# A change to a kernel

A Trainium2 kernel in raw Bass. Each change is traced through the code before it is run; then its result is given, and at the end why.

## The kernel

This version passes the check below. Parts that the changes do not touch are left out, as marked.

~~~python
from contextlib import ExitStack
import concourse.bass as bass
import concourse.mybir as mybir
P = 128
F = 128
# ... lines 6 to 11 stand in the diff
HALF = 16
BODY = 2 * HALF
CW = 7
ACW = F + 2
SQSLOTS = 4
PSLOTS = 4
PASSES = 5
# ... lines 19 to 23 left out
class Steps:
    def __init__(self, eng, sem, start, per_round):
        self.eng, self.sem, self.start, self.n, self.per_round = eng, sem, start, 0, per_round
    def __call__(self, ins):
        self.n += 1
        ins.then_inc(self.sem, 1)
        self.eng.wait_ge(self.sem, self.start + self.n)
    def end(self):
        assert self.n == self.per_round, self.n
def gnn_kernel(nc, x, src, dst, edge_weight, node_vec1, L0_W1, L0_b1, L0_W2, L0_b2, L1_W, L1_b, L2_W, L2_b,
               Wf, bf, f_gamma, f_beta, Wg, bg, g_gamma, g_beta, n_gamma, n_beta, out):
    f32, i32, i16, u16 = mybir.dt.float32, mybir.dt.int32, mybir.dt.int16, mybir.dt.uint16
    ALU, ACT, AX = mybir.AluOpType, mybir.ActivationFunctionType, mybir.AxisListType
    DVE, PE = mybir.EngineType.DVE, mybir.EngineType.PE
    N, E = x.shape[0], src.shape[0]
# ... lines 39 to 41 left out
    NW = -(-N // P)
    NT = -(-E // P)
    ROUNDS = -(-(NT + NW) // BODY)
    NI = ROUNDS * BODY
    HALVES = 2 * ROUNDS
    TROWS = NI - NW
# ... lines 48 to 55 stand in the diff
    IG = NI // P
    TB = -(-TILES // P)
# ... lines 58 to 64 stand in the diff
    ETAIL = E - (NT - 1) * P
    FAR = 1 << 20
    CC = CW * F
    SCW = F + 1
    ctx = ExitStack()
    with ctx:
        def sb(name, shape, dt=f32):
            return ctx.enter_context(nc.sbuf_tensor(name, shape, dt))
        def sem(name):
            return ctx.enter_context(nc.semaphore(name))
# ... lines 75 to 81 stand in the diff
        ptable = dram("ptable", [NPAD, ACW])
        zrows = dram("zrows", [HALVES, P, HALF * F])
        dl_rows = dram("dl_rows", [NTAB, P])
# ... lines 85 to 99 stand in the diff
        iota_col = sb("iota_col", [P, P])
        iota_row = sb("iota_row", [P, 1])
        node_id = sb("node_id", [P, NW + 1])
        is_node = sb("is_node", [P, NW])
        no_edges = sb("no_edges", [P, NW])
        dinv = sb("dinv", [P, NW])
        dinv2 = sb("dinv2", [P, NW])
        node_w = sb("node_w", [P, NW])
        w1 = sb("w1", [P, HID])
        w2 = sb("w2", [P, HM, F])
        w_l1 = sb("w_l1", [P, F])
# ... lines 111 to 124 stand in the diff
        small = sb("small", [P, 14, NW + 1])
        stats = sb("stats", [P, CW, 6])
        mv = sb("mv", [P, 2, CW, 2])
# ... lines 128 to 135 stand in the diff
        s_tick = sem("tick")
        def dyn(ap, start, n):
            return ap[:, bass.ds(start, n)]
        def windows(ap, w, n=1):
            return ap[:, bass.ds(w, n), 0:F]
        def node_rows(tab, c):
# ... lines 142 to 163 left out
            straight(range(begin + 2 * rounds, n + lag))
        def after(eng, *waits):
            for s, v in waits:
                if not (isinstance(v, int) and v <= 0):
                    eng.wait_ge(s, v)
# ... lines 169 to 177 stand in the diff
            "last_wide", "last_kept", "setup_dve", "rooted", "setup_pe", "weights_copied"))
        s_cmp, s_idx, s_conv, s_low, s_in, s_ptr, s_item = (sem(n) for n in (
            "tiles_before", "tile_numbers", "tile_dst_float", "edges_before", "edges_before_summed", "row_pointers", "item_tiles"))
        s_tabs, s_tabt, s_tabk, s_win, s_act = (sem(n) for n in (
            "item_numbers", "item_numbers_transposed", "item_numbers_kept", "item_numbers_in", "setup_act"))
# ... lines 183 to 193 stand in the diff
        wload = work[:, 0, 0:2 * F].rearrange("p (a f) -> p a f", a=2)
        shift = work[:, 1, 0:P]
        wrap = work[:, 1, P:2 * P]
        first = work[:, 1, 2 * P:3 * P]
        pads = work[:, 1, 3 * P:5 * P]
        tile_cnt, row_ptr, bound, item_id, item_w, item_w128, wplus1 = (small[:, k, :] for k in range(7))
        tile_idx = small[:, 7, 0:2 * CW].bitcast(i32)
        in_tile = small[:, 8, 0:2 * CW]
        item_t = small[:, 9, 0:IG].bitcast(i32)
        TABS = 3 * IG + RG
        field_at, need_at = (small[:, 10, TABS + k * IG:TABS + (k + 1) * IG] for k in range(2))
        bound_tab = sb("bound_tab", [1, GROUPS], u16)
        win_at, slot_at, ready_at = (small[:, 10, k * IG:(k + 1) * IG] for k in range(3))
        release_at = small[:, 10, 3 * IG:TABS]
        tile_f = small[:, 7, 2 * CW:2 * CW + IG]
# ... lines 209 to 216 stand in the diff
        no_dst = work[0:BODY, 0, 2 * F:3 * F]
        found = ring_flat[:, 0:2 * CC].rearrange("p (b k f) -> p b k f", b=2, f=F)
        found_i = found.bitcast(i32)
        LASTS = E // P
        lower = work[:, 2:4, :].rearrange("p b (k f) -> p b k f", f=F)
        got = [ring[:, 2 * h:2 * h + 2, 0:P] for h in range(2)]
# ... lines 223 to 227 left out
        with nc.Block() as block:
            @block.gpsimd
            def _(pool):
# ... lines 231 to 234 left out
                nc.gpsimd.memset(pads.bitcast(i32)[:, P:2 * P], FAR).then_inc(s_pad, 1)
                nc.gpsimd.memset(xs[:, NW - 1, :], 0.0).then_inc(s_pad, 1)
                nc.gpsimd.memset(node_w[:], 0.0).then_inc(s_pad, 1)
# ... lines 238 to 252 left out
                nc.gpsimd.iota(wplus1[:, 0:NW], [[1, NW]], base=1, channel_multiplier=0, **kw).then_inc(s_const, 1)
# ... lines 254 to 256 left out
                pool.wait_ge(s_rows, 4 * 16)
                def find(c, h, _):
                    gate(pool, (s_idx, c + 1))
                    for k in range(CW):
                        pool.indirect_dma_start(
                            out=found_i[:, h, k, :], out_offset=None, in_=dst_rows,
                            in_offset=bass.IndirectOffsetOnAxis(ap=tile_idx[:, h * CW + k:h * CW + k + 1], axis=0),
# ... lines 264 to 266 left out
                def get(g, h, _):
                    gate(pool, (s_item, g + 1))
                    for k, rows_of in enumerate((dst_rows, ew_rows)):
                        o = got[h][:, k, :]
                        pool.indirect_dma_start(
                            out=o.bitcast(i32) if k == 0 else o, out_offset=None, in_=rows_of,
                            in_offset=bass.IndirectOffsetOnAxis(ap=tcol[:, h:h + 1], axis=0)).then_inc(got_in[k][h], 16)
                skewed(pool, (0, get), n=IG)
            @block.sync
            def _(sp):
                sp.wait_ge(s_pad, 3)
                full = (NT - 1) * P
                sp.dma_start(last_i[:, 0:LASTS], dst[0:LASTS * P].rearrange("(t e) -> t e", e=P)[:, P - 1:P].rearrange("t o -> o t")).then_inc(s_last, 16)
                for rows_of, a, pad, s_copied in ((dst_rows, dst, pads.bitcast(i32)[:, P:2 * P], s_rows),
                                                  (ew_rows, edge_weight, pads[:, 0:P], s_wrows)):
                    sp.dma_start(rows_of[0:NT - 1, :], a[0:full].rearrange("(t e) -> t e", e=P)).then_inc(s_copied, 16)
                    sp.dma_start(rows_of[NT - 1:NT, 0:ETAIL], a[full:E].rearrange("(t e) -> t e", t=1)).then_inc(s_copied, 16)
                    if ETAIL < P:
                        sp.dma_start(rows_of[NT - 1:NT, ETAIL:P], pad[0:1, ETAIL:P]).then_inc(s_copied, 16)
                    else:
                        sp.dma_start(rows_of[NT:NT + 1, :], pad[0:1, :]).then_inc(s_copied, 16)
                    sp.dma_start(rows_of[NT:TROWS, :], pad[0:TROWS - NT, :]).then_inc(s_copied, 16)
                main = (TB - 1) * P
                sp.dma_start(src_i[:, 0:TB - 1, :], src[0:main * P].rearrange("(b t e) -> t b e", t=P, e=P)).then_inc(s_src, 16)
                if NT - 1 > main:
                    sp.dma_start(src_i[0:NT - 1 - main, TB - 1, :], src[main * P:full].rearrange("(t e) -> t e", e=P)).then_inc(s_src, 16)
                else:
                    sp.sem_inc(s_src, 16)
                sp.dma_start(src_i[NT - 1 - main:NT - main, TB - 1, 0:ETAIL], src[full:E].rearrange("(t e) -> t e", t=1)).then_inc(s_src, 16)
                sp.wait_ge(s_tabk, 1)
# ... lines 297 to 303 stand in the diff
                    gate(sp, (s_dlrow, g + 1))
                    sp.dma_start(dl_rows[bass.ds(g * P, P), :], dl_row[h]).then_inc(s_dlout[h], 16)
                skewed(sp, (0, store_dl), n=IG)
                sp.wait_ge(s_win, 6 * 16)
                for h in range(2):
                    sp.wait_ge(s_dlout[h], 16 * ((IG + 1 - h) // 2))
            @block.scalar
            def _(act):
                act.wait_ge(s_pad, 3)
# ... lines 313 to 328 left out
                for to, of in loads:
                    act.dma_start(to, of).then_inc(s_weights, 16)
                act.wait_ge(s_rows, 4 * 16)
                act.dma_start(xs[:, 0:NW - 1, :], x[0:(NW - 1) * P, :].rearrange("(w p) f -> p w f", p=P)).then_inc(s_x, 16)
                act.dma_start(xs[0:TAIL, NW - 1, :], x[(NW - 1) * P:N, :]).then_inc(s_x, 16)
                act.wait_ge(s_weights, 16 * len(loads))
                act.wait_ge(s_src, 48)
                nc.scalar.copy(src_f, src_i).then_inc(s_srcf, 1)
                for k, b in enumerate(range(0, TB, 4)):
# ... lines 338 to 345 stand in the diff
                def convert(c, h, c2):
                    gate(act, (found_in[h], 16 * CW * c2 + 16 * CW))
                    nc.scalar.copy(found[:, h], found_i[:, h]).then_inc(s_conv, 1)
                skewed(act, (0, convert))
                act.wait_ge(s_dve, SEARCHED + 3)
# ... lines 351 to 355 left out
                for k, of in enumerate((ready_t, need_t)):
                    last_of = of.rearrange("g (a b i) -> g a b i", b=HALF // BLOCK, i=BLOCK)[:, :, :, BLOCK - 1]
                    last = nc.scalar.copy(plan_t[:, :, HALF + k::2], last_of)
                last.then_inc(s_tabk, 1)
                def keep_weights(g, h, _):
                    gate(act, (s_tr, g + 1))
# ... lines 362 to 368 stand in the diff
                nc.vector.memset(ew_tab[:, NI:NTAB], 0.0)
                nc.vector.memset(no_dst, -1.0).then_inc(s_added, PSLOTS)
                dve.wait_ge(s_last, 16)
                nc.vector.tensor_copy(last_f, last_i).then_inc(s_lastc, 1)
                for c in range(0, TROWS, 512):
# ... lines 374 to 378 left out
                dve.wait_ge(s_const, 1)
                nc.vector.tensor_scalar(is_node[:], node_id[:, 0:NW], float(N), None, ALU.is_lt)
                def count_tiles(c, h, _):
                    for k in range(CW):
                        w = c * CW + k
                        gate(dve, (s_cmp, w - 1))
                        nc.vector.tensor_scalar(junk16[(h * CW + k) % 2], last_b, dyn(node_id, w, 1), 0.0, ALU.is_lt, ALU.add,
                                                accum_out=dyn(tile_cnt, w, 1)).then_inc(s_cmp, 1)
                    gate(dve, (s_cmp, c * CW + CW))
                    nc.vector.tensor_scalar(tile_idx[:, h * CW:(h + 1) * CW], dyn(tile_cnt, c * CW, CW), 0.0, None, ALU.add).then_inc(s_idx, 1)
                def count_edges(c, h, _):
                    dve.wait_ge(s_conv, c + 1)
                    nc.vector.tensor_tensor(lower[:, h], found[:, h],
                                            dyn(node_id, c * CW, CW).unsqueeze(2).to_broadcast([P, CW, F]), ALU.is_lt).then_inc(s_low, 1)
                    dve.wait_ge(s_low, c + 1)
                    nc.vector.tensor_reduce(in_tile[:, h * CW:(h + 1) * CW], lower[:, h], AX.X, ALU.add).then_inc(s_in, 1)
                    dve.wait_ge(s_in, c + 1)
                    nc.vector.scalar_tensor_tensor(dyn(row_ptr, c * CW, CW), dyn(tile_cnt, c * CW, CW), float(P),
                                                   in_tile[:, h * CW:(h + 1) * CW], ALU.mult, ALU.add).then_inc(s_ptr, 1)
# ... lines 398 to 404 left out
                nc.vector.tensor_scalar(no_edges[:], deg, 0.0, None, ALU.is_equal)
                step(nc.vector.tensor_scalar(deg, deg, 1.0, None, ALU.add))
                step(nc.vector.tensor_tensor(bound[:, 0:NW], bank[5][:, 0:NW], wplus1[:, 0:NW], ALU.add))
                step(nc.vector.tensor_tensor(le, bound[:, 0:NW].unsqueeze(1).to_broadcast([P, IG, NW]),
                                             item_id[:, 0:IG].unsqueeze(2).to_broadcast([P, IG, NW]), ALU.is_le))
                step(nc.vector.tensor_reduce(item_w[:, 0:IG], le, AX.X, ALU.add))
# ... lines 411 to 423 stand in the diff
                nc.vector.memset(bound_tab[:, GROUPS - 1:GROUPS], NI)
                step(nc.vector.tensor_tensor(le_g, bank[5][:, 0:NW - 1].unsqueeze(1).to_broadcast([P, RG, NW - 1]),
                                             tile_last.unsqueeze(2).to_broadcast([P, RG, NW - 1]), ALU.is_le))
                step(nc.vector.tensor_reduce(release_at, le_g, AX.X, ALU.add))
                step(nc.vector.scalar_tensor_tensor(release_at, release_at, 2.0, tile_last, ALU.add, ALU.add))
                nc.vector.tensor_scalar(release_at, release_at, float(NI), None, ALU.min).then_inc(s_tabs, 1)
                step.end()
                def keep_dl(g, h, _):
                    gate(dve, (s_tr, g + 1))
                    nc.vector.tensor_scalar(dyn(dl_tab, g * P, P), bank[1][:, 0:P], 0.0, None, ALU.add).then_inc(s_dlkept, 1)
# ... lines 434 to 438 left out
                def stage_tiles(g, h, _):
                    after(dve, (s_tr, g - 1))
                    nc.vector.tensor_scalar(tcol[:, h:h + 1], dyn(item_t, g, 1), 0, None, ALU.add).then_inc(s_item, 1)
# ... lines 442 to 446 left out
            def _(pe):
                pe.wait_ge(s_const, 1)
                pe.wait_ge(s_lastc, 1)
                for c in range(0, TROWS, 512):
                    n = min(512, TROWS - c)
                    nc.tensor.matmul(bank[c // 512][:, 0:n], ones[0:1, :], last_f[:, c:c + n], start=True, stop=True).then_inc(s_lastb, 1)
                pe.wait_ge(s_weights, 16 * 17)
                nc.tensor.transpose(bank[6][:, 0:F], wload[:, 0, :], ident[:])
                nc.tensor.transpose(bank[6][:, F:2 * F], wload[:, 1, :], ident[:]).then_inc(s_pe, 1)
                pe.wait_ge(s_srcf, 1)
                for k, b in enumerate(range(0, TB, 4)):
                    if k > 0:
                        pe.wait_ge(s_srck, k)
                    for j in range(min(4, TB - b)):
                        last = nc.tensor.transpose(bank[7][:, j * P:(j + 1) * P], src_f[:, b + j, :], ident[:])
                    last.then_inc(s_srct, 1)
# ... lines 463 to 482 left out
        class LayerNorm:
            s_stats, s_mv, s_root, s_inv, s_r, s_rb, s_relu = (sem(f"norm_{k}") for k in (
# ... lines 485 to 496 left out
            def root(self, act, c, h):
                act.wait_ge(self.s_mv, self.base + c + 1)
                nc.scalar.activation(self.std[h], mv[:, h, :, 1], ACT.Sqrt, bias=eps_ln[:]).then_inc(self.s_root, 1)
            def factors(self, dve, c, h):
# ... lines 501 to 505 left out
                nc.vector.tensor_tensor(r, r, dyn(self.scale, c * CW, CW), ALU.mult).then_inc(self.s_r, 1)
                dve.wait_ge(self.s_r, self.base + c + 1)
                nc.vector.scalar_tensor_tensor(b, mv[:, h, :, 0], -1.0, r, ALU.mult, ALU.mult).then_inc(self.s_rb, 1)
            def relu(self, act, c, h):
                gate(act, (self.s_rb, self.base + c + 1))
                for k in range(CW):
                    last = nc.scalar.activation(self.to(c, h, k), one_window(xs, c * CW + k), ACT.Relu,
                                                bias=self.b[h][:, k:k + 1], scale=self.r[h][:, k:k + 1])
# ... lines 514 to 532 left out
            last.then_inc(s_lin, 1)
        s_stored = sem("table_stored")
        s_stored_of = [sem(f"table_stored{h}") for h in range(2)]
        def store_tables(sp, before, ready):
            with sp.Fori(0, CHUNKS) as c:
# ... lines 538 to 580 stand in the diff
                skip_runtime_bounds_check_because="the tables hold numbers of windows, slots and items")
            return vals
        def item_windows(eng, q):
            return table_values(eng, WIN, q * HALF, HALF, NW * ACW)
# ... lines 585 to 666 stand in the diff
            @block.vector
            def _(dve):
                nc.vector.tensor_tensor(deg_r, dinv[:], is_node[:], ALU.mult).then_inc(s_mask, 1)
                dve.wait_ge(s_mask, 1)
                def variance(c, h, _):
                    dve.sem_inc(s_tick, 1)
# ... lines 673 to 677 left out
            @block.gpsimd
            def _(pool):
                pool.wait_ge(s_b2, 48)
                with pool.Fori(0, CHUNKS) as c:
                    gate(pool, ln.done(c))
# ... lines 683 to 690 stand in the diff
                sp.wait_ge(s_b2, 48)
        pass_over_edges(0, weighted=False, count_weights=True)
        s_v, s_y, s_tr, s_kept, s_hid, s_h1, s_lin, s_rows, s_root = (sem(n) for n in (
            "mlp_steps", "mlp_scaled", "mlp_transposed", "mlp_kept", "mlp_hidden", "mlp_relu", "mlp_out", "mlp_rows",
            "mlp_root"))
        HC = CC // 2
        y, y_t, h1 = buffers[0:2], buffers[2:4], (buffers[4:6], buffers[6:8])
        with nc.Block() as block:
            @block.gpsimd
            def _(pool):
                def scale(c, h, _):
                    gate(pool, (s_tr, c - 1))
                    nc.gpsimd.tensor_tensor(chunk(y[h]), windows(acc, c * CW, CW), over_f(dyn(dinv, c * CW, CW)), ALU.mult).then_inc(s_y, 1)
                skewed(pool, (0, scale))
            @block.vector
            def _(dve):
# ... lines 707 to 713 left out
                with dve.Fori(0, CHUNKS) as c:
# ... lines 715 to 718 left out
                    last.then_inc(s_rows, 1)
# ... lines 720 to 759 left out
        pass_over_edges(1, weighted=False, count_weights=False)
        s_y, s_x, s_tot, s_zero = (sem(n) for n in ("l1_scaled", "l1_x", "l1_total", "l1_zero"))
# ... lines 762 to 816 left out
        pass_over_edges(2, weighted=False, count_weights=False)
        s_y, s_sq, s_sum, s_norm, s_max, s_rn, s_tr, s_kept, s_lin, s_x, s_mask = (sem(n) for n in (
# ... lines 819 to 882 left out
        pass_over_edges(3, weighted=True, count_weights=False)
        s_y, s_tr, s_kept, s_lin, s_x, s_htr, s_hkept, s_proj, s_kept1, s_kept2, s_added_h = (sem(n) for n in (
# ... lines 885 to 897 left out
        with nc.Block() as block:
# ... lines 899 to 908 left out
            def _(dve):
                def keep_projections(c, h, c2):
# ... lines 911 to 916 left out
                    nc.vector.tensor_scalar(acc[:, bass.ds(c * CW, CW), F], scores[:, :, 1], 0.0, None, ALU.add).then_inc(s_kept2, 1)
                def add_linear(c, h, _):
# ... lines 919 to 922 left out
                    last.then_inc(s_x, 1)
# ... lines 924 to 949 left out
            def _(act):
# ... lines 951 to 959 left out
                def keep_projections(c, h, c2):
# ... lines 961 to 965 left out
                    nc.scalar.copy(pstage[h][:, :, SCW], dyn(node_w, c * CW, CW)).then_inc(s_kept1, 1)
                skewed(act, (2, lambda c, h, _: ln.root(act, c, h)), (0, keep), (3, keep_h), (2, relu), (4, keep_projections))
            @block.sync
            def _(sp):
                def store(c, h, _):
                    gate(sp, (s_kept1, c + 1), (s_kept2, c + 1))
                    sp.dma_start(node_rows(ptable, c), pstage[h]).then_inc(s_stored_of[h], 16)
# ... lines 973 to 975 left out
        s_dl, s_spread, s_compared, s_in, s_sq, s_sqsum, s_zsum = (sem(n) for n in (
            "z_dst", "z_dst_wide", "z_dst_compared", "z_in_window", "z_square", "z_square_summed", "z_summed"))
        s_zout = [sem(f"z_out{h}") for h in range(2)]
        s_scores = sem("z_scores")
        no = 4
        items0 = no * NI
        added0 = 0
        dl_row = work_flat[0:1, 0:HALF * P]
        onehot_t = onehot[:].rearrange("p (h u) f -> p h (u f)", h=2)
        z_stats = bank[7]
        zero_stats = work_flat[:, HALF * P:HALF * P + SCW]
        squares = work_flat[:, HALF * P + SCW:HALF * P + SCW * (1 + SQSLOTS)].rearrange("p (s f) -> p s f", f=SCW)
# ... lines 988 to 994 stand in the diff
            @block.gpsimd
# ... lines 996 to 1005 stand in the diff
                    dve.wait_ge(s_spread, PARTS * q + j + 1)
                    nc.vector.tensor_scalar(onehot_t[:, h, j * 512:(j + 1) * 512], bank[4 + j % 2][:], iota_row[:], None,
                                            ALU.is_equal).then_inc(s_compared, 1)
                    if j == PARTS - 1:
                        d = dyn(dl_tab, q * HALF, HALF)
                        nc.vector.tensor_scalar(low, d, 0.0, None, ALU.is_ge).then_inc(s_in, 1)
                        dve.wait_ge(s_in, q + 1)
                        nc.vector.scalar_tensor_tensor(in_win[:, h, :], d, float(P), low, ALU.is_lt, ALU.mult).then_inc(s_onehot, 1)
                def summed(n, h, u):
                    dve.wait_ge(s_added, PSLOTS + added0 + n + 1)
                    dve.wait_ge(s_zsum, n + 1)
                    nc.vector.scalar_tensor_tensor(z_sum, zbuf[:, h, u, 0:SCW], in_win[:, h, u:u + 1], z_sum,
                                                   ALU.mult, ALU.add).then_inc(s_zsum, 1)
                for j in range(PARTS):
                    build(0, 0, j)
                with dve.Fori(0, ROUNDS) as i:
                    for h in range(2):
                        q = 2 * i + h
                        dve.wait_ge(s_zout[h], 16 * i + 16)
                        dve.wait_ge(s_scores, q + 1)
                        at, ready = item_slots(dve, q)
                        for u in range(HALF):
                            if u == PART_AT[0]:
                                dve.wait_ge(s_sqsum, q * HALF + SQSLOTS)
                            if u in PART_AT:
# ... lines 1031 to 1037 stand in the diff
                            if u >= 1:
                                summed(n - 1, h, u - 1)
                        summed(BODY * i + (h + 1) * HALF - 1, h, HALF - 1)
            @block.tensor
            def _(pe):
                pe.wait_ge(s_zsum, 1)
                nc.tensor.matmul(z_stats[0:1, SCW:2 * SCW], ones[:, 0:1], zero_stats, start=True, stop=False, skip_group_check=True)
                def spread(q, j):
# ... lines 1046 to 1048 left out
                    nc.tensor.matmul(bank[4 + j % 2][:], ones[0:1, :], dl_row[:, j * 512:(j + 1) * 512], start=True, stop=True).then_inc(s_spread, 1)
                for j in range(PARTS):
                    spread(0, j)
                def summed(i, h, u):
                    pe.wait_ge(s_sq, BODY * i + h * HALF + u + 1)
                    nc.tensor.matmul(z_stats[0:1, SCW:2 * SCW], in_win[:, h, u:u + 1], squares[:, u % SQSLOTS, :],
                                     start=False, stop=False, skip_group_check=True).then_inc(s_sqsum, 1)
                with pe.Fori(0, ROUNDS) as i:
                    for h in range(2):
                        pe.wait_ge(s_onehot, no * HALVES + 2 * i + h + 1)
                        at = item_windows(pe, 2 * i + h)
                        for u in range(HALF):
                            if u in PART_AT:
                                spread(2 * i + h + 1, PART_AT.index(u))
                            pe.wait_ge(s_added, added0 + BODY * i + h * HALF + u + 1)
                            nc.tensor.matmul(bank[u % PSLOTS][:, 0:ACW], onehot_t[:, h, u * P:(u + 1) * P],
                                             acc_flat[:, bass.ds(at[u], ACW)], start=True, stop=True).then_inc(s_prod, 1)
# ... lines 1066 to 1070 left out
                pe.wait_ge(s_zsum, NI + 1)
                nc.tensor.matmul(z_stats[0:1, 0:SCW], ones[:, 0:1], z_sum, start=True, stop=True, skip_group_check=True)
            @block.scalar
            def _(act):
                def load_dst(q):
                    gate(act, (s_spread, PARTS * q))
                    act.dma_start(dl_row, dl_rows[bass.ds(q * HALF, HALF), :].rearrange("(o i) e -> o (i e)", o=1)).then_inc(s_dl, 16)
                for h in range(2):
                    act.sem_inc(s_zout[h], 16)
                    act.sem_inc(s_scores, 1)
                load_dst(0)
                load_dst(1)
                act.sem_inc(s_sqsum, SQSLOTS)
                with act.Fori(0, ROUNDS) as i:
                    for h in range(2):
                        for u in range(HALF):
                            n = BODY * i + h * HALF + u
                            act.wait_ge(s_sqsum, n + 1)
                            act.sem_inc(s_tick, 1)
                            act.wait_ge(s_added, PSLOTS + added0 + n + 1)
                            nc.scalar.activation(squares[:, u % SQSLOTS, :], zbuf[:, h, u, 0:SCW], ACT.Square).then_inc(s_sq, 1)
# ... lines 1092 to 1094 left out
                        act.dma_start(zrows[bass.ds(q, 1), :, :].rearrange("o p (u f) -> p (o u) f", f=F), zbuf[:, h, :, 0:F]).then_inc(s_zout[h], 16)
                        nc.scalar.copy(dyn(score_tab, q * HALF, HALF), zbuf[:, h, :, F])
                        nc.scalar.copy(dyn(weight_tab, q * HALF, HALF), zbuf[:, h, :, SCW]).then_inc(s_scores, 1)
                for h in range(2):
                    act.wait_ge(s_zout[h], 16 * ROUNDS + 16)
                act.wait_ge(s_dl, 16 * (HALVES + 2))
        s_v, s_root, s_wide, s_silu, s_exp = (sem(n) for n in ("bn_steps", "bn_root", "bn_wide", "bn_silu", "bn_exp"))
# ... lines 1102 to 1145 left out
        no = 5
        items0 = no * NI
# ... lines 1148 to 1155 left out
        with nc.Block() as block:
# ... lines 1157 to 1185 left out
            def _(dve):
                def matrix(h, q, u):
                    col = q * HALF + u
# ... lines 1189 to 1196 left out
                def step(i, b, ahead):
                    q = 4 * i + b
                    h = b % 2
                    at = item_windows(dve, q)
# ... lines 1201 to 1239 left out
        with nc.Block() as block:
            @block.vector
            def _(dve):
# ... lines 1243 to 1273 left out
                def add(c, h, _):
# ... lines 1275 to 1342 left out
~~~

## The check

Each version is built for the chip and then run in the instruction-level simulator with its race detector on. The run must end, and the outputs must be finite and agree with the reference within bounds. A version can fail by a data race, a semaphore race, a deadlock, NaN or inf, wrong values, a read of memory that it has not written, or a refusal by the build. The simulator fills memory that was never written with NaN and refuses most reads of bytes that still belong to an earlier tile. The race detector takes semaphore waits and drains, with what follows from them, as order. Queue order serves between TensorE's matmuls and transposes, except in the row-tile case below; on another engine it does not order a compute instruction's write after an earlier compute instruction's read, whatever the distance. It also counts as data races, when nothing orders them, two engines on one PSUM bank and 32-partition quadrant, reads included; two matmuls from different row tiles of one tiling mode into one bank and quadrant; and two Pool instructions in which different Q7 cores both read or both write the same 16 partitions, the cores being counted from each operand's start partition. A wait on an engine's compute instruction covers its earlier compute instructions. Most reads of SBUF or PSUM bytes last written under another tensor's name are refused, padding included.

## Change 1, to the kernel above

~~~diff
--- before.py
+++ after.py
@@ -6,6 +6,10 @@
 GT = 8
 SLOTS = 4 * GT
 READY_STEP = 4
+RGROUPS = 8
+LEAD = 4
+Z_RGROUPS = 4
+Z_LEAD = 2
 BLOCK = 8
 GROUP = 4
 ACC_BANKS = 4
@@ -48,8 +52,8 @@
     TROUNDS = -(-NT // SLOTS)
     TILES = TROUNDS * SLOTS
     TGROUPS = TILES // GT
-    LAST_TILES = [max(0, min(GT, NT - (TILES - SLOTS) - h * GT)) for h in range(4)]
-    assert TROUNDS >= 3 and min(LAST_TILES[0:2]) == GT
+    RSLOTS = RGROUPS * GT
+    assert TGROUPS == -(-NT // GT) and 2 * SLOTS * ACW >= RSLOTS * F
     NTAB = NI + BODY
     CHUNKS = NW // CW
     assert CHUNKS * CW == NW and NI % P == 0 and TILES >= TROWS >= NT
@@ -58,7 +62,7 @@
     RG = -(-TGROUPS // P)
     GROUPS = -(-NW // GROUP)
     WSLOTS = ACC_BANKS * GROUP
-    WORDS = HALF // 2 + HALF // BLOCK
+    WORDS = HALF + 2 * (HALF // BLOCK)
     assert GT & (GT - 1) == 0 and SLOTS & (SLOTS - 1) == 0 and TB == IG and NT > (TB - 1) * P
     NPAD = NW * P
     TAIL = N - (NW - 1) * P
@@ -75,7 +79,6 @@
         def dram(name, shape, dt=f32):
             return nc.dram_tensor(name, shape, dt, kind="Internal").ap()
         ctx.enter_context(nc.allow_non_contiguous_dma(reason="strided columns of small vectors"))
-        src_cols = dram("src_cols", [P, TB * P], i32)
         dst_rows = dram("dst_rows", [TROWS, P], i32)
         ew_rows = dram("ew_rows", [TROWS, P])
         table = dram("table", [NPAD, F])
@@ -85,15 +88,20 @@
         xs = sb("xs", [P, NW, F])
         acc = sb("acc", [P, NW + 1, ACW])
         acc_flat = acc[:].rearrange("p w f -> p (w f)")
-        ring = sb("ring", [P, SLOTS, ACW])
-        ring_flat = ring[:].rearrange("p u f -> p (u f)")
+        rows_buf = sb("rows_buf", [P, 2 * SLOTS * ACW])
+        ring_flat = rows_buf[:, 0:SLOTS * ACW]
+        ring = ring_flat.rearrange("p (u f) -> p u f", f=ACW)
+        zbuf_flat = rows_buf[:, SLOTS * ACW:2 * SLOTS * ACW]
+        zbuf = zbuf_flat.rearrange("p (h u f) -> p h u f", h=2, f=ACW)
+        wide_ring = rows_buf[:, 0:RSLOTS * F].rearrange("p (u f) -> p u f", f=F)
         onehot = sb("onehot", [P, BODY, P])
         work_flat = sb("work", [P, 2 * HALF * P])
         work = work_flat[:, 0:4 * CC].rearrange("p (a c) -> p a c", a=4)
-        zbuf = sb("zbuf", [P, 2, HALF, ACW])
         dl_tab = sb("dl_tab", [P, NTAB])
         ew_tab = sb("ew_tab", [P, NTAB])
-        idx_stage = sb("idx_stage", [P, 4, GT], i32)
+        tile_cols = sb("tile_cols", [P, NW + NI])
+        weight_tab = tile_cols[:, 0:NI]
+        idx_tab = tile_cols[:, NW:NW + NI].bitcast(i32).rearrange("p (b e) -> p b e", e=P)
         ident = sb("ident", [P, P])
         ones = sb("ones", [P, P])
         zero_row = sb("zero_row", [1, 512])
@@ -111,14 +119,12 @@
         w_l2 = sb("w_l2", [P, F])
         w_z = sb("w_z", [P, 2, SCW])
         b1c = sb("b1c", [P, HM])
-        weight_tab = sb("weight_tab", [P, NI])
         score_tab = ew_tab[:, 0:NI]
-        rows_all = sb("rows", [7, max(7 * SCW, HALVES * WORDS)])
+        rows_all = sb("rows", [7, max(7 * SCW, HALVES * WORDS // 2)])
         rows = rows_all[0:1, 0:7 * SCW].rearrange("o (a f) -> o a f", f=SCW)
         WIN, SLOT = (rows_all[k:k + 1, :].bitcast(i16) for k in range(1, 3))
         READY, RELEASE, BOUND = (rows_all[k:k + 1, :].bitcast(u16) for k in range(3, 6))
-        PLAN = rows_all[6:7, 0:HALVES * WORDS].bitcast(i32)
-        PLAN16 = rows_all[6:7, 0:HALVES * WORDS].bitcast(u16)
+        PLAN = rows_all[6:7, 0:HALVES * WORDS // 2].bitcast(u16)
         BGF, GAMMA, BETA, RT0, RT1, RT2, RT3 = range(7)
         wide = sb("wide", [P, 4, SCW])
         eps_ln = sb("eps_ln", [P, 1])
@@ -128,8 +134,7 @@
         sc16 = sb("sc16", [P, 8, HALF])
         psum = ctx.enter_context(nc.psum_tensor("psum", [P, 8, 512], f32))
         bank = [psum[:, b, :] for b in range(8)]
-        psum_flat = psum[:].rearrange("p b f -> p (b f)")
-        s_staged = [sem(f"idx_staged{h}") for h in range(4)]
+        psum_slots = psum[:].rearrange("p b (k f) -> p (b k) f", f=F)
         s_onehot = sem("onehot_built")
         s_prod = sem("product_done")
         s_added = sem("product_added")
@@ -169,9 +174,9 @@
         def gate(eng, *waits):
             after(eng, *waits)
             eng.sem_inc(s_tick, 1)
-        s_const, s_pad, s_rows, s_last, s_weights, s_x, s_src, s_srcf, s_srct, s_srck, s_srco = (sem(n) for n in (
+        s_const, s_pad, s_rows, s_last, s_weights, s_x, s_src, s_srcf, s_srct, s_srck = (sem(n) for n in (
             "const", "pad", "rows_copied", "last_loaded", "weights", "x_loaded", "src_loaded", "src_float", "src_transposed",
-            "src_kept", "src_out"))
+            "src_kept"))
         found_in = [sem(f"found{h}") for h in range(2)]
         got_in = [[sem(f"got_{k}{h}") for h in range(2)] for k in ("dst", "weight")]
         s_lastb, s_lastc, s_dve, s_cnt, s_pe, s_wrows = (sem(n) for n in (
@@ -183,11 +188,10 @@
         s_dlrow, s_tr, s_kept, s_dlkept = (sem(n) for n in ("dl_row", "transposed", "weights_kept", "dl_kept"))
         s_dlout = [sem(f"dl_out{h}") for h in range(2)]
         onehot_flat = onehot[:].rearrange("p u f -> p (u f)")
-        zbuf_flat = zbuf[:].rearrange("p h u f -> p (h u f)")
         last_b = onehot_flat[:, 0:TROWS // 2 + 1].bitcast(i16)[:, 0:TROWS]
         junk16 = [b.bitcast(i16)[:, 0:TROWS] for b in (onehot_flat[:, TROWS:TROWS + TROWS // 2 + 1],
                                                        zbuf_flat[:, 2 * TROWS + P:2 * TROWS + P + TROWS // 2 + 1])]
-        src_i = onehot_flat[:, onehot_flat.shape[1] - TB * P:].bitcast(i32).rearrange("p (b e) -> p b e", e=P)
+        src_i = idx_tab
         src_f = ring_flat[:, ring_flat.shape[1] - TB * P:].rearrange("p (b e) -> p b e", e=P)
         last_i = zbuf_flat[0:1, 0:TROWS].bitcast(i32)
         last_f = zbuf_flat[0:1, TROWS:2 * TROWS]
@@ -209,8 +213,9 @@
         tile_slot, tile_group = (small[:, 8, k:k + IG].bitcast(i32) for k in (2 * CW, 2 * CW + IG))
         tile_last = small[:, 9, IG:IG + RG]
         item_wi, item_wg = (small[:, 9, IG + RG + k * IG:IG + RG + (k + 1) * IG].bitcast(i32) for k in range(2))
+        tile_rslot, item_slot = (small[:, 9, IG + RG + k * IG:IG + RG + (k + 1) * IG].bitcast(i32) for k in (2, 3))
         tabs_t = zbuf_flat[0:TABS, 2 * TROWS:2 * TROWS + P // 2].bitcast(i16)
-        plan_t = onehot_flat[0:IG, 0:P // HALF * WORDS].bitcast(u16).rearrange("g (a k) -> g a k", k=2 * WORDS)
+        plan_t = onehot_flat[0:IG, 0:P // HALF * WORDS // 2].bitcast(u16).rearrange("g (a k) -> g a k", k=WORDS)
         deg = small[:, 11, 0:NW]
         deg_r = small[:, 12, 0:NW]
         tcol = small[:, 13, 0:2].bitcast(i32)
@@ -297,7 +302,7 @@
                 for k, (tab, step) in enumerate(((WIN, 1), (SLOT, 1), (READY.bitcast(i16), READY_STEP))):
                     sp.dma_start(tab[:, 0:NI // step], tabs_t[k * IG:(k + 1) * IG, step - 1::step]).then_inc(s_win, 16)
                 sp.dma_start(RELEASE[:, 0:RG * P], tabs_t[3 * IG:TABS, :].bitcast(u16)).then_inc(s_win, 16)
-                sp.dma_start(PLAN16, plan_t.rearrange("g a k -> g (a k)")).then_inc(s_win, 16)
+                sp.dma_start(PLAN, plan_t.rearrange("g a k -> g (a k)")).then_inc(s_win, 16)
                 sp.wait_ge(s_added, PSLOTS)
                 sp.dma_start(dl_rows[NI:NTAB, :], no_dst).then_inc(s_win, 16)
                 def store_dl(g, h, _):
@@ -338,8 +343,6 @@
                     act.wait_ge(s_srct, k + 1)
                     n = min(4, TB - b)
                     nc.scalar.copy(src_i[:, b:b + n, :], bank[7][:, 0:n * P].rearrange("p (b e) -> p b e", e=P)).then_inc(s_srck, 1)
-                act.wait_ge(s_srck, -(-TB // 4))
-                act.dma_start(src_cols.rearrange("p (b e) -> p b e", e=P), src_i).then_inc(s_srco, 16)
                 act.wait_ge(s_pe, 1)
                 nc.scalar.copy(w_l1[:], bank[6][:, 0:F])
                 nc.scalar.copy(w_l2[:], bank[6][:, F:2 * F])
@@ -362,7 +365,7 @@
                     nc.scalar.copy(dyn(ew_tab, g * P, P), bank[0][:, 0:P]).then_inc(s_kept, 1)
                 skewed(act, (0, keep_weights), n=IG)
                 act.wait_ge(s_x, 32)
-                act.wait_ge(s_srco, 16)
+                act.wait_ge(s_srck, -(-TB // 4))
             @block.vector
             def _(dve):
                 nc.vector.memset(dl_tab[:, NI:NTAB], -1.0)
@@ -411,13 +414,15 @@
                 nc.vector.tensor_scalar(item_w128[:, 0:IG], item_w[:, 0:IG], float(P), None, ALU.mult)
                 step(nc.vector.tensor_tensor(tile_f, item_id[:, 0:IG], item_w[:, 0:IG], ALU.subtract))
                 nc.vector.tensor_scalar(win_at, item_w[:, 0:IG], float(ACW), None, ALU.mult)
+                nc.vector.tensor_copy(item_wi, item_w[:, 0:IG])
                 step(nc.vector.tensor_copy(item_t, tile_f))
-                nc.vector.tensor_copy(item_wi, item_w[:, 0:IG])
                 nc.vector.tensor_scalar(tile_slot, item_t, SLOTS - 1, None, ALU.bitwise_and)
+                nc.vector.tensor_scalar(tile_rslot, item_t, RSLOTS - 1, None, ALU.bitwise_and)
+                nc.vector.tensor_scalar(item_slot, item_wi, WSLOTS - 1, None, ALU.bitwise_and)
                 step(nc.vector.tensor_scalar(tile_group, item_t, GT.bit_length() - 1, None, ALU.arith_shift_right))
                 nc.vector.tensor_scalar(slot_at, tile_slot, float(ACW), None, ALU.mult)
                 nc.vector.tensor_scalar(ready_at, tile_group, 1.0, None, ALU.add)
-                nc.vector.scalar_tensor_tensor(field_at, item_w[:, 0:IG], float(SLOTS), tile_slot, ALU.mult, ALU.add)
+                nc.vector.scalar_tensor_tensor(field_at, item_slot, float(RSLOTS), tile_rslot, ALU.mult, ALU.add)
                 step(nc.vector.tensor_scalar(item_wg, item_wi, GROUP.bit_length() - 1, None, ALU.arith_shift_right))
                 nc.vector.tensor_scalar(need_at, item_wg, 1.0, None, ALU.add)
                 nc.vector.tensor_scalar(bound_tab[:, 0:GROUPS - 1], bound[0:1, GROUP - 1:GROUP * (GROUPS - 1):GROUP], float(NI), None, ALU.min)
@@ -538,43 +543,38 @@
                 gate(sp, ready(c))
                 sp.dma_start(node_rows(table, c), windows(acc, c * CW, CW)).then_inc(s_stored, 16)
             sp.wait_ge(s_stored, 16 * CHUNKS * (before + 1))
-        s_landed = sem("rows_landed")
-        def gather_sems(no):
-            return [sem(f"gathered{no}_{h}") for h in range(4)]
-        def gather_rounds(pool, no, gathered, tab, width):
-            def group(i, h, tiles):
-                gate(pool, (s_staged[h], 16 * (no * TROUNDS + 1) + 16 * i))
-                for k in range(tiles):
+        gathered = [sem(f"gathered{k}") for k in range(RGROUPS)]
+        s_landed = [sem(f"rows_landed{no}") for no in range(PASSES)]
+        s_free = [sem(f"rows_free{no}") for no in range(PASSES)]
+        def tiles_of(g):
+            return min(GT, NT - g * GT)
+        def landed_count(no, g):
+            whole = sum(tiles_of(k) for k in range(g % RGROUPS, TGROUPS, RGROUPS))
+            return 16 * (no * whole + sum(tiles_of(k) for k in range(g % RGROUPS, g + 1, RGROUPS)))
+        def gather_tiles(pool, no, tab, slots, groups, width):
+            for g in range(TGROUPS):
+                if g >= groups:
+                    pool.wait_ge(s_free[no], g - groups + 1)
+                for k in range(tiles_of(g)):
+                    t = g * GT + k
                     pool.indirect_dma_start(
-                        out=ring_flat[:, (h * GT + k) * width:(h * GT + k + 1) * width], out_offset=None, in_=tab,
-                        in_offset=bass.IndirectOffsetOnAxis(ap=idx_stage[:, h, k:k + 1], axis=0),
-                    ).then_inc(gathered[h], 16)
-            with pool.Fori(0, TROUNDS - 1) as i:
-                for h in range(4):
-                    group(i, h, GT)
-            for h in range(4):
-                group(TROUNDS - 1, h, LAST_TILES[h])
-        def stage(sp, h, g):
-            sp.dma_start(idx_stage[:, h, :], src_cols[:, bass.ds(g * GT, GT)]).then_inc(s_staged[h], 16)
-        def feed_gathers(sp, no, gathered, s_done, done0):
-            for g in range(2):
-                sp.wait_ge(gathered[g], 16 * GT)
-                sp.sem_inc(s_landed, 1)
-                stage(sp, g + 2, g + 2)
-            with sp.Fori(0, TROUNDS - 1) as i:
-                releases = table_values(sp, RELEASE, 4 * i, 4, NI)
-                for h in range(4):
-                    sp.wait_ge(gathered[(h + 2) % 4], 16 * GT * (1 + (h + 2) // 4) + 16 * GT * i)
-                    sp.sem_inc(s_landed, 1)
-                    sp.wait_ge(s_done, releases[h] + done0)
-                    sp.sem_inc(s_tick, 1)
-                    stage(sp, h, 4 * i + h + 4)
-            for h in range(2, 4):
-                sp.wait_ge(gathered[h], 16 * GT * (TROUNDS - 1) + 16 * LAST_TILES[h])
-                sp.sem_inc(s_landed, 1)
-            if no < PASSES - 1:
-                for g in range(2):
-                    stage(sp, g, g)
+                        out=slots[:, t % (groups * GT), 0:width], out_offset=None, in_=tab,
+                        in_offset=bass.IndirectOffsetOnAxis(ap=idx_tab[:, t // P, t % P:t % P + 1], axis=0),
+                    ).then_inc(gathered[g % RGROUPS], 16)
+        def relay_rows(sp, no, groups, lead, s_done, done0):
+            def landed(g):
+                sp.wait_ge(gathered[g % RGROUPS], landed_count(no, g))
+                sp.sem_inc(s_landed[no], 1)
+            for g in range(lead):
+                landed(g)
+            for g in range(TGROUPS):
+                if g + lead < TGROUPS:
+                    landed(g + lead)
+                if g + groups < TGROUPS:
+                    if g % 4 == 0:
+                        releases = table_values(sp, RELEASE, g, 4, NI)
+                    sp.wait_ge(s_done, releases[g % 4] + done0)
+                    sp.sem_inc(s_free[no], 1)
         def table_values(eng, tab, start, n, largest):
             _, vals = nc.values_load_multi_w_load_instructions(
                 tab[:, bass.ds(start, n)], engines=[eng.engine], min_val=0, max_val=largest,
@@ -585,82 +585,82 @@
         def item_slots(eng, q):
             n = HALF // READY_STEP
             return table_values(eng, SLOT, q * HALF, HALF, (SLOTS - 1) * ACW), table_values(eng, READY, q * n, n, TGROUPS)
-        weight_cols = bank[ACC_BANKS + 1]
-        s_cleared, s_evicted, s_open = (sem(n) for n in ("banks_cleared", "windows_evicted", "windows_open"))
+        s_cleared, s_evicted, s_same = (sem(n) for n in ("banks_cleared", "windows_evicted", "edges_matched"))
+        s_open = [sem(f"windows_open{no}") for no in range(4)]
         def acc_group(g):
             n = min(GROUP, NW - g * GROUP)
             return acc[:, g * GROUP:g * GROUP + n, 0:F], chunk(bank[g % ACC_BANKS][:, 0:n * F])
+        def weight_group(g):
+            n = min(GROUP, NW - g * GROUP)
+            return acc[:, g * GROUP:g * GROUP + n, F], psum_slots[:, WSLOTS + g % ACC_BANKS * GROUP:WSLOTS + g % ACC_BANKS * GROUP + n, 0]
         def pass_over_edges(no, weighted, count_weights):
             items0 = no * NI
-            gathered = gather_sems(no)
-            opened0 = no * GROUPS
             with nc.Block() as block:
                 @block.gpsimd
                 def _(pool):
-                    gather_rounds(pool, no, gathered, table, F)
+                    gather_tiles(pool, no, table, wide_ring, RGROUPS, F)
                 @block.sync
                 def _(sp):
-                    feed_gathers(sp, no, gathered, s_prod, items0)
+                    relay_rows(sp, no, RGROUPS, LEAD, s_prod, items0)
                 @block.vector
                 def _(dve):
-                    def build(h, q):
-                        for u in range(HALF):
-                            col = q * HALF + u
-                            last = nc.vector.tensor_scalar(
-                                onehot[:, h * HALF + u, :], iota_col[:], dyn(dl_tab, col, 1),
-                                dyn(ew_tab, col, 1) if weighted else None, ALU.is_equal,
-                                ALU.mult if weighted else ALU.bypass)
-                        last.then_inc(s_onehot, 1)
-                    for h in range(2):
-                        build(h, h)
-                    with dve.Fori(0, ROUNDS - 1) as i:
-                        for h in range(2):
-                            dve.wait_ge(s_prod, items0 + BODY * i + (h + 1) * HALF)
-                            build(h, 2 * i + h + 2)
+                    for q in range(HALVES):
+                        if q >= 2:
+                            dve.wait_ge(s_prod, items0 + (q - 1) * HALF)
+                        m = onehot[:, q % 2 * HALF:(q % 2 + 1) * HALF, :]
+                        dl, ew = (tab[:, q * HALF:(q + 1) * HALF].unsqueeze(2).to_broadcast([P, HALF, P]) for tab in (dl_tab, ew_tab))
+                        same = nc.vector.tensor_tensor(m, iota_col[:].unsqueeze(1).to_broadcast([P, HALF, P]), dl, ALU.is_equal)
+                        if weighted:
+                            same.then_inc(s_same, 1)
+                            dve.wait_ge(s_same, q + 1)
+                            same = nc.vector.tensor_tensor(m, m, ew, ALU.mult)
+                        same.then_inc(s_onehot, 1)
                 @block.scalar
                 def _(act):
+                    def fill(g):
+                        sums, held = acc_group(g)
+                        last = nc.scalar.copy(held, sums)
+                        if count_weights:
+                            sums, held = weight_group(g)
+                            last = nc.scalar.copy(held, sums)
+                        last.then_inc(s_open[no], 1)
                     act.wait_ge(s_cleared, no + 1)
                     for g in range(ACC_BANKS):
-                        sums, held = acc_group(g)
-                        nc.scalar.copy(held, sums).then_inc(s_open, 1)
+                        fill(g)
                     for g in range(GROUPS):
                         if g % 5 == 0:
                             ends = table_values(act, bound_tab, g, min(5, GROUPS - g), NI)
                         act.wait_ge(s_prod, ends[g % 5] + items0)
                         sums, held = acc_group(g)
-                        nc.scalar.copy(sums, held).then_inc(s_evicted, 1)
+                        last = nc.scalar.copy(sums, held)
+                        if count_weights:
+                            sums, held = weight_group(g)
+                            last = nc.scalar.copy(sums, held)
+                        last.then_inc(s_evicted, 1)
                         if g + ACC_BANKS < GROUPS:
-                            act.wait_ge(s_evicted, opened0 + g + 1)
-                            sums, held = acc_group(g + ACC_BANKS)
-                            nc.scalar.copy(held, sums).then_inc(s_open, 1)
-                    if count_weights:
-                        nc.scalar.activation(acc[:, 0:NW, F], weight_cols[:, 0:NW], ACT.Identity, bias=ones[:, 0:1])
+                            act.wait_ge(s_evicted, no * GROUPS + g + 1)
+                            fill(g + ACC_BANKS)
                 @block.tensor
                 def _(pe):
-                    for b in (*range(ACC_BANKS), ACC_BANKS + 1):
+                    for b in range(2 * ACC_BANKS if count_weights else ACC_BANKS):
                         last = nc.tensor.matmul(bank[b], zero_row[:, 0:P], zero_row[:], start=True, stop=True, skip_group_check=True)
                     last.then_inc(s_cleared, 1)
-                    with pe.Fori(0, ROUNDS) as i:
-                        for h in range(2):
-                            q = 2 * i + h
-                            words = table_values(pe, PLAN, q * WORDS, WORDS, (1 << 31) - 1)
-                            pe.wait_ge(s_onehot, no * HALVES + q + 1)
-                            for u in range(HALF):
-                                if u % BLOCK == 0:
-                                    waits = words[HALF // 2 + u // BLOCK]
-                                    pe.wait_ge(s_landed, (waits & 0x7FFF) + no * TGROUPS)
-                                    pe.wait_ge(s_open, ((waits >> 16) & 0x7FFF) + opened0)
-                                item = words[u // 2]
-                                slot = (item >> 9) & (SLOTS - 1) * F if u % 2 else (item & SLOTS - 1) << 7
-                                at = (item >> 14) & (WSLOTS - 1) * F if u % 2 else (item & (WSLOTS - 1) * SLOTS) << 2
-                                m = onehot[:, h * HALF + u, :]
-                                last = nc.tensor.matmul(psum_flat[:, bass.ds(at, F)], m, ring_flat[:, bass.ds(slot, F)],
+                    for q in range(HALVES):
+                        plan = table_values(pe, PLAN, q * WORDS, WORDS, max(WSLOTS * RSLOTS - 1, TGROUPS, GROUPS))
+                        pe.wait_ge(s_onehot, no * HALVES + q + 1)
+                        for u in range(HALF):
+                            if u % BLOCK == 0:
+                                pe.wait_ge(s_landed[no], plan[HALF + 2 * (u // BLOCK)])
+                                pe.wait_ge(s_open[no], plan[HALF + 2 * (u // BLOCK) + 1])
+                            col = q * HALF + u
+                            m = onehot[:, q % 2 * HALF + u, :]
+                            held = psum_slots[:, bass.ds(plan[u] // RSLOTS, 1), :].rearrange("p o f -> p (o f)")
+                            rows_t = wide_ring[:, bass.ds(plan[u] % RSLOTS, 1), :].rearrange("p o f -> p (o f)")
+                            last = nc.tensor.matmul(held, m, rows_t, start=False, stop=False, skip_group_check=True)
+                            if count_weights:
+                                last = nc.tensor.matmul(psum_slots[:, bass.ds(plan[u] // RSLOTS + WSLOTS, 1), 0], m, ew_tab[:, col:col + 1],
                                                         start=False, stop=False, skip_group_check=True)
-                                if count_weights:
-                                    w = (item >> 21 if u % 2 else item >> 5) & 127
-                                    last = nc.tensor.matmul(weight_cols[:, bass.ds(w, 1)], m, dyn(ew_tab, BODY * i + h * HALF + u, 1),
-                                                            start=False, stop=False, skip_group_check=True)
-                                last.then_inc(s_prod, 1)
+                            last.then_inc(s_prod, 1)
         s_mask, s_b2 = (sem(n) for n in ("ln0_mask", "ln0_bias"))
         ln = LayerNorm(0, deg_r, to_acc)
         with nc.Block() as block:
@@ -683,8 +683,6 @@
                     nc.gpsimd.tensor_tensor(windows(xs, c * CW, CW), windows(xs, c * CW, CW), over_w(wide[:, 0, 0:F]), ALU.add)
             @block.sync
             def _(sp):
-                for g in range(2):
-                    stage(sp, g, g)
                 for k, b in enumerate((L0_b2, L1_b, L2_b)):
                     sp.dma_start(wide[:, k, 0:F], b.partition_broadcast(P)).then_inc(s_b2, 16)
                 store_tables(sp, 0, ln.done)
@@ -988,7 +986,6 @@
         z_sum = wide[:, 0, :]
         in_win = sc16[:, 0:2, :]
         low = sc16[:, 2, :]
-        gathered = gather_sems(no)
         PARTS = HALF * P // 512
         PART_AT = tuple(2 + 3 * j for j in range(PARTS))
         with nc.Block() as block:
@@ -996,10 +993,10 @@
             def _(pool):
                 nc.gpsimd.memset(zero_stats, 0.0)
                 nc.gpsimd.memset(z_sum, 0.0).then_inc(s_zsum, 1)
-                gather_rounds(pool, no, gathered, ptable, ACW)
+                gather_tiles(pool, no, ptable, ring, Z_RGROUPS, ACW)
             @block.sync
             def _(sp):
-                feed_gathers(sp, no, gathered, s_added, PSLOTS)
+                relay_rows(sp, no, Z_RGROUPS, Z_LEAD, s_added, PSLOTS)
             @block.vector
             def _(dve):
                 def build(h, q, j):
@@ -1031,7 +1028,7 @@
                                 build(1 - h, q + 1, PART_AT.index(u))
                             n = BODY * i + h * HALF + u
                             if u % READY_STEP == 0:
-                                dve.wait_ge(s_landed, ready[u // READY_STEP] + no * TGROUPS)
+                                dve.wait_ge(s_landed[no], ready[u // READY_STEP])
                             dve.wait_ge(s_prod, items0 + n + 1)
                             nc.vector.tensor_tensor(zbuf[:, h, u, :], bank[u % PSLOTS][:, 0:ACW],
                                                     ring_flat[:, bass.ds(at[u], ACW)], ALU.add).then_inc(s_added, 1)
~~~

### Trace

1. Hunks, in order.
- Constants: RGROUPS=8, LEAD=4, Z_RGROUPS=4, Z_LEAD=2. RSLOTS=64 replaces LAST_TILES, with a new assert on TGROUPS. WORDS goes from 10 int32 to 20 u16.
- Buffers: `src_cols` and `idx_stage` go. `ring` and `zbuf` become views of `rows_buf`, and `wide_ring` covers both. `tile_cols` holds `weight_tab` and `idx_tab`. `src_i` moves to `idx_tab`.
- Semaphores: `s_staged` and `s_srco` go. `gathered` becomes 8 shared semaphores; `s_landed` and `s_open` become per pass; `s_free` (per pass) and `s_same` are new.
- Setup: `tile_rslot` and `item_slot` are new, `field_at` is recomposed, `item_wi` moves up, and PLAN is u16.
- Gathers: `gather_tiles` and `relay_rows` are unrolled.
- Pass body: one-hots are built by `tensor_tensor`, matmuls go through `psum_slots`, and weights go into banks 4 to 7.
- Z pass: uses the new helpers with 4 groups.

2. Shapes. N and E are not printed. The asserts and buffers allow, for instance, NW=98, NT=1563: NT+NW=1661, ROUNDS=52, NI=1664, TILES=1568, TROWS=1566, HALVES=104, TGROUPS=196, GROUPS=25, IG=TB=13, RG=2. The new assert then holds: ceil(1563/8)=196, and 2·32·130=8320 ≥ 64·128=8192. These sizes serve as a worked case only.

3. Does the plan layout survive? Before, `plan_t` had 2·10=20 u16 per half. Now it has WORDS=20 u16 in the same 8·20/2=80 floats per partition. PLAN takes HALVES·20 u16 = 13·160. The copy `plan_t[:, :, HALF + k::2]` puts ready at 16 and 18, and need at 17 and 19. PE reads `plan[HALF + 2*(u//BLOCK)]` and the next one. They match.

4. Plan value. `field_at` = item_slot·64 + tile_rslot, at most 15·64+63 = 1023. PE takes `// RSLOTS` (0 to 15), `% RSLOTS` (0 to 63), and `+ WSLOTS` (16 to 31) in a 32-slot `psum_slots`. All are in bounds. `item_wi` is now written before `step(nc.vector.tensor_copy(item_t, tile_f))`, whose wait covers it before `item_slot` reads it. `tile_rslot` and `item_slot` lie before `step(... tile_group ...)`, so `field_at` is ordered too. In `small[:, 9]` the columns used end before 5·13+2=67, below 99.

5. `src_i` now sits under `idx_tab`. DMAs write it, ACT copies it to `src_f`, PE transposes it, and ACT writes it back with s_srck. ACT's tail waits s_srck, and pool reads it in later blocks. `copy(src_f, src_i)` also reads the rows past the last tile; what fills them is in left-out lines, presumably through the name `src_i`.

6. `weight_tab` columns 0..NI-1 overlap `idx_tab` columns NW..NW+NI-1. Does the Z pass overwrite indices still needed? After half q, ACT writes columns up to c=16q+15, destroying the index of tile c-98 and below. Item c uses tile c-w with w ≤ 98, so any destroyed tile that is ever gathered is no later than the tile already consumed. The chain is gathered → s_landed[4] → DVE's s_added → ACT's wait on every u. The gap is closed by `act.wait_ge(s_added, ...)`.

7. Gather ring. Group g ≥ 8 waits `s_free[no] >= g-7`. SP increments that only after `s_done >= releases[g % 4] + done0`, for group g-8. First trips: groups 0 to 7 are free. g=8 waits for 1, which comes after landed(0..4) and release 0. Middle, g=100: needs 93 frees. Last, g=195: needs 188, and SP frees g=0..187, which is 188. The count is exact.

8. Counts on `gathered`. Group g lands at 16·(no·whole + tiles so far). Group g+8 on the same semaphore is issued only after free(g), which follows landed(g). Two groups therefore never fill one wait; the Trainium skill's warning on DMAs sharing a semaphore is met by waiting for the full sum. With 4 slots groups in Z, residue 8 still holds. The last group has 3 tiles, counted by `tiles_of`.

9. Deadlock? At release g, SP has announced landed through g+4 (g+2 in Z). Release g includes up to two items past the group, and an 8-item block can reach at most about two groups on. Thus PE's block wait is satisfied before SP stalls. In Z the step is 4 items with 8 tiles per group, reaching g+1 at most, while g+2 is announced. No cycle appears.

10. One-hots. `q >= 2` waits s_prod ≥ items0+(q-1)·16, that is, half q-2 finished. PE waits no·HALVES+q+1. The in-place multiply waits s_same ≥ q+1, used in pass 3 only. Both broadcasts are 3-D patterns like the existing `le`. Values: iota equals dl, times ew, unchanged.

11. PSUM. Window slot w&15 lies in bank (w//4)%4, which is `acc_group`'s bank g%4. The weight lands in slot+16, bank 4+g%4, column 0; `weight_group` reads the same. The zero matmul sets has_written in all 8 banks in pass 0 and 4 otherwise, so by the Trainium skill's PSUM page later matmuls add onto ACT's data. ACT reads bank g%4 only after s_prod passes the group's end. PE returns to it only after `s_open[no]`, incremented by the last copy of `fill`. Weight banks follow the same protocol. Pad items have w=98, slot 2 and need 25, and GROUPS is 25. No shared bank at one time.

12. Weight seed. Before, ACT wrote weights plus `ones` into `acc[:, 0:NW, F]`. Now `fill` copies `acc[..., F]` into PSUM and the sums come back without +1. For equal values that column must hold 1.0 before pass 0. Printed lines write only columns 0:F by then (`to_acc`, `windows`); the setup lines 231–234, 238–252 and 254–256 are left out. If the column is unset, `fill` reads memory that was never written, which the check fails; if zero, wrong degrees. The self-loop design (`acc` seeded with the node's own row) fits a column seeded with 1, yet no printed line closes this.

13. Unfilled slots. Every `wide_ring` slot is written in pass 0 if NT ≥ 64; pad items meet finite old rows with a zero one-hot. Pad group numbers stay at most TGROUPS because TILES ≥ TROWS.

14. Space and semaphores. `tile_cols` adds NW·4=392 bytes per partition and `idx_stage` gives back 128, so growth is 264; the total cannot be formed. Semaphores fall: 4 staged, 20 gathered, 1 landed, 1 open and 1 src go (27), and 8+5+5+4+1=23 come.

15. Weighing. Ring reuse, index overlap, plan fields and PSUM banks close on printed waits. The riskiest new access is the read of `acc[:, g*GROUP:..., F]` in `fill`, which needs a 1.0 seed from unprinted setup. Nothing printed contradicts that seed, and the rest of the rewrite is consistent. The forecast is a pass, with a read of unwritten memory or wrong degrees as the main alternatives.

Verdict before the run: it passes the check (chance of passing: 60 in 100).

### Result

The version passed the check.

## Why change 1 passed

A near version failed with a data race:

~~~text
PsumBankConflict: PSUM bank conflict (core 0): PE WRITE(psum) and the earlier Activation WRITE(psum) both use PSUM bank 5, partitions 0-31, and nothing orders them: the earlier instruction is Activation instruction #178 and engine PE is only synchronized with Activation instructions through #172.
Prior Instruction I-7987 : ACT TensorCopy out=[dt.float32@psum_set+2572:[[4096, 128], [1, 4]]] in=[dt.float32@acc_set+1688:[[12870, 128], [130, 4]]]  update:S[windows_open0]++1
[cut]
~~~

From that version to this one:

~~~diff
--- before.py
+++ after.py
@@ -586,5 +586,4 @@
             n = HALF // READY_STEP
             return table_values(eng, SLOT, q * HALF, HALF, (SLOTS - 1) * ACW), table_values(eng, READY, q * n, n, TGROUPS)
-        weight_cols = bank[ACC_BANKS + 1]
         s_cleared, s_evicted, s_same = (sem(n) for n in ("banks_cleared", "windows_evicted", "edges_matched"))
         s_open = [sem(f"windows_open{no}") for no in range(4)]
@@ -594,5 +593,5 @@
         def weight_group(g):
             n = min(GROUP, NW - g * GROUP)
-            return acc[:, g * GROUP:g * GROUP + n, F], weight_cols[:, g % ACC_BANKS * GROUP:g % ACC_BANKS * GROUP + n]
+            return acc[:, g * GROUP:g * GROUP + n, F], psum_slots[:, WSLOTS + g % ACC_BANKS * GROUP:WSLOTS + g % ACC_BANKS * GROUP + n, 0]
         def pass_over_edges(no, weighted, count_weights):
             items0 = no * NI
@@ -644,5 +643,5 @@
                 @block.tensor
                 def _(pe):
-                    for b in (*range(ACC_BANKS), ACC_BANKS + 1):
+                    for b in range(2 * ACC_BANKS if count_weights else ACC_BANKS):
                         last = nc.tensor.matmul(bank[b], zero_row[:, 0:P], zero_row[:], start=True, stop=True, skip_group_check=True)
                     last.then_inc(s_cleared, 1)
@@ -660,5 +659,5 @@
                             last = nc.tensor.matmul(held, m, rows_t, start=False, stop=False, skip_group_check=True)
                             if count_weights:
-                                last = nc.tensor.matmul(weight_cols[:, bass.ds(plan[u] // RSLOTS, 1)], m, ew_tab[:, col:col + 1],
+                                last = nc.tensor.matmul(psum_slots[:, bass.ds(plan[u] // RSLOTS + WSLOTS, 1), 0], m, ew_tab[:, col:col + 1],
                                                         start=False, stop=False, skip_group_check=True)
                             last.then_inc(s_prod, 1)
~~~

The riskiest place is the weight accumulator that ACT now seeds and evicts per group while PE keeps accumulating. ACT's `fill(g)` and PE's matmuls are ordered group by group, through `s_open[no]` and `s_prod`, so that protocol is sound only if groups in flight together share no bank.

The passing code meets this. `psum_slots` has four slots per bank, so `WSLOTS + g % ACC_BANKS * GROUP` starts bank 4 + g % 4, and PE's `plan[u] // RSLOTS + WSLOTS` lands in the same bank.

The near version kept all four groups' weights in `weight_cols = bank[ACC_BANKS + 1]`, at columns g % 4 · 4. The message shows it: offset 2572 is 5·512 + 12, bank 5, group 3's columns, copied from `acc` offset 1688 = 12·130 + 128, window 12, column F. PE is synchronized only through ACT #172, not #178. With two copies per fill, PE was likely on group 0's weights; its instruction is cut. If so, the columns differ; the bank and partitions 0-31 are shared either way, as the message says.

The deciding rule is in the message, and the Trainium skill's PSUM page agrees: two engines on one bank and quadrant must be ordered, whatever the address. `range(2 * ACC_BANKS if count_weights else ACC_BANKS)` also clears all four weight banks before use; the near version cleared only bank 5 for weights.

On a chip. No chip run of this version is shown, and a pass in the simulator leaves that open.

The trace in hindsight. Step 11 decided it: it matched window slot, weight slot and bank 4 + g % 4, then put both banks under the same `s_prod` and `s_open[no]` protocol. The recount of plan words, frees (188), the last group (3 tiles), space (264 bytes) and semaphores (27 out, 23 in) agrees, and the message's row of 12870 = 99·130 confirms the assumed NW of 98.

Step 12 rested on left-out setup lines; the matching finite outputs settle that column F held a usable seed. Step 5's padding rows and step 9's meaning of the release count also rested partly on left-out lines; no failure came from either in this run.

To carry over. When a PSUM accumulator gains a second engine that seeds or evicts part of it while matmuls go on, map each in-flight group to its bank and quadrant: disjoint columns in one bank do not separate the engines.
